# A change to a kernel

A Trainium2 kernel in Tile for eight cores. Each change is traced through the code before it is run; then its result is given, and at the end why.

## The inputs

From the reference program:

~~~python
kernel_name = 'mk_xattn_ffn_d1_seqx_r8_6ff82c'
~~~

The reference program's inputs, by name, type and shape, before any split over the cores:

~~~text
x: bfloat16 [16, 256, 128]
ctx_1024: bfloat16 [16, 1601, 128]
L0_xattn_wq: bfloat16 [128, 128]
L0_xattn_bq: bfloat16 [128]
L0_xattn_wk: bfloat16 [128, 128]
L0_xattn_bk: bfloat16 [128]
L0_xattn_wv: bfloat16 [128, 128]
L0_xattn_bv: bfloat16 [128]
L0_xattn_wo: bfloat16 [128, 128]
L0_xattn_bo: bfloat16 [128]
L0_ffn_gate_w: bfloat16 [32, 128]
L0_ffn_gate_bias: bfloat16 [32]
L0_ffn_w_gate: bfloat16 [32, 64, 128]
L0_ffn_w_up: bfloat16 [32, 64, 128]
L0_ffn_w_down: bfloat16 [32, 128, 64]
L0_ffn_sh_gate: bfloat16 [128, 128]
L0_ffn_sh_up: bfloat16 [128, 128]
L0_ffn_sh_down: bfloat16 [128, 128]
~~~

## The kernel

This version passes the check below.

~~~python
import math
from collections import deque
from concourse import mybir, bass
import concourse.tile as tile
BF = mybir.dt.bfloat16
F32 = mybir.dt.float32
AF = mybir.ActivationFunctionType
OP = mybir.AluOpType
AX = mybir.AxisListType
ENG = mybir.EngineType
D = 128
NK = 1601
NKT = 13
KP = 1664
E = 32
NU = 17
BATCH = 2
NQ = 128
SHARD = ("core_a", "core_b", "hbm")
def input_shard_spec():
    return {"x": (SHARD, None, None), "ctx_1024": (SHARD, None, None)}
def kernel(tc, ins, outs):
    nc = tc.nc
    x, ctx = ins["x"], ins["ctx_1024"]
    SC = 1.0 / math.sqrt(8.0)
    LIMIT = 64.0
    with (
        tc.sbuf_pool(name="const", bufs=1) as cp,
        tc.sbuf_pool(name="work", bufs=2) as wp,
        tc.sbuf_pool(name="pp", bufs=10) as ppool,
        tc.sbuf_pool(name="lp", bufs=5) as lp,
        tc.tile_pool(name="dp", bufs=1, space=bass.MemoryType.DRAM) as dp,
        tc.psum_pool(name="pe", bufs=2) as pe_pool,
        tc.psum_pool(name="pacc", bufs=1) as pa,
        tc.psum_pool(name="pmm", bufs=3) as pm,
    ):
        def mm_tile(shape, dt=F32):
            return pm.tile(shape, dt, name="mm", tag="mm")
        keep = tc.keep_in_program_order
        xin = cp.tile([128, 4, 128], BF, name="xin")
        xv = x[:, :, :].rearrange("b (t p) d -> p (b t) d", p=128)
        wqkv = cp.tile([128, 3, 128], BF, name="wqkv")
        ctxT = cp.tile([128, 2, KP], BF, name="ctxT")
        bqk = cp.tile([128, 2], BF, name="bqk")
        warm = cp.tile([128, 1], F32, name="warm")
        mhalf = cp.tile([128, 4], F32, name="mhalf")
        idf = cp.tile([128, 128], F32, name="idf")
        idb = cp.tile([128, 128], BF, name="idb")
        nc.sync.dma_start(out=xin[:, 0:2, :], in_=xv[:, 0:2, :])
        nc.scalar.dma_start(out=wqkv[:, 0, :], in_=ins["L0_xattn_wk"][:, :])
        nc.scalar.dma_start(out=wqkv[:, 1, :], in_=ins["L0_xattn_wq"][:, :])
        nc.scalar.dma_start(out=wqkv[:, 2, :], in_=ins["L0_xattn_wv"][:, :])
        nc.scalar.dma_start(out=xin[:, 2:4, :], in_=xv[:, 2:4, :])
        nc.gpsimd.memset(idf[:], 0.0)
        nc.gpsimd.affine_select(
            out=idf[:], in_=idf[:], pattern=[[-1, 128]], compare_op=OP.not_equal,
            fill=1.0, base=0, channel_multiplier=1)
        nc.gpsimd.memset(mhalf[:], -0.5)
        nc.gpsimd.dma_start(out=bqk[:, 1:2], in_=ins["L0_xattn_bk"][:].unsqueeze(1))
        nc.gpsimd.dma_start(out=bqk[:, 0:1], in_=ins["L0_xattn_bq"][:].unsqueeze(1))
        nc.vector.memset(warm[:], 0.0)
        nc.scalar.activation(out=warm[:], in_=warm[:], func=AF.Exp)
        keep(nc.vector.tensor_copy(idb[:], idf[:]))
        mask = cp.tile([128, 8], F32, name="mask")
        keep(nc.vector.tensor_reduce(
            out=mask[:], in_=idf[:].rearrange("p (j s d) -> p s j d", j=2, s=8), op=OP.add, axis=AX.XY))
        maskb = cp.tile([128, 8], BF, name="maskb")
        keep(nc.vector.tensor_copy(maskb[:], mask[:]))
        headsel = cp.tile([128, 16], F32, name="headsel")
        keep(nc.vector.tensor_reduce(
            out=headsel[:], in_=idf[:].rearrange("p (h d) -> p h d", d=8), op=OP.add, axis=AX.X))
        ones = cp.tile([128, 128], BF, name="ones")
        nc.vector.memset(ones[:], 1.0)
        for b, c0, c1 in ((0, 0, 512), (0, 512, 1600), (1, 0, 800), (1, 800, 1600)):
            nc.sync.dma_start_transpose(out=ctxT[:, b, c0:c1], in_=ctx[b, c0:c1, :])
        bvb = cp.tile([128, 128], BF, name="bvb")
        nc.gpsimd.dma_start(out=bvb[:], in_=ins["L0_xattn_bv"][:].unsqueeze(0).to_broadcast([128, 128]))
        nc.gpsimd.dma_start(out=ctxT[:, :, 1600:1601], in_=ctx[:, 1600:1601, :].rearrange("b s d -> d b s"))
        vx = cp.tile([128, 2, NKT, 16, 32], BF, name="vx")
        nc.vector.memset(vx[:, 0, 0:4].rearrange("p t h f -> p (t h f)").bitcast(F32), 0.0)
        for a in range(2):
            nc.vector.memset(vx[:, 0, 0:4, 8 * a:8 * a + 8, 16 * a + 8], 1.0)
        def fill_vx():
            for b, t0, t1 in ((0, 4, 8), (0, 8, 13), (1, 0, 6), (1, 6, 13)):
                keep(nc.gpsimd.memset(vx[:, b, t0:t1].rearrange("p t h f -> p (t h f)").bitcast(F32), 0.0))
                for a in range(2):
                    keep(nc.gpsimd.memset(vx[:, b, t0:t1, 8 * a:8 * a + 8, 16 * a + 8], 1.0))
        bob = cp.tile([128, 128], BF, name="bob")
        nc.sync.dma_start(out=bob[:], in_=ins["L0_xattn_bo"][:].unsqueeze(0).to_broadcast([128, 128]))
        gbb = cp.tile([128, E], BF, name="gbb")
        nc.sync.dma_start(out=gbb[:], in_=ins["L0_ffn_gate_bias"][:].unsqueeze(0).to_broadcast([128, E]))
        won = cp.tile([128, 128], BF, name="won")
        nc.sync.dma_start(out=won[:], in_=ins["L0_xattn_wo"][:, :])
        gwT = cp.tile([128, E], BF, name="gwT")
        wgT = cp.tile([128, NU, 128], BF, name="wgT")
        wuT = cp.tile([128, NU, 128], BF, name="wuT")
        wdT = cp.tile([128, NU, 128], BF, name="wdT")
        wdn = cp.tile([128, E, 64], BF, name="wdn")
        nc.sync.dma_start(out=wdn[:], in_=ins["L0_ffn_w_down"][:, :, :].rearrange("e h i -> h e i"))
        nc.sync.dma_start_transpose(out=gwT[:], in_=ins["L0_ffn_gate_w"][:, :])
        nc.sync.dma_start_transpose(
            out=wgT[:, 0:16, :].rearrange("p a b -> p (a b)"),
            in_=ins["L0_ffn_w_gate"][:, :, :].rearrange("e i h -> (e i) h"))
        nc.sync.dma_start_transpose(
            out=wuT[:, 0:16, :].rearrange("p a b -> p (a b)"),
            in_=ins["L0_ffn_w_up"][:, :, :].rearrange("e i h -> (e i) h"))
        nc.sync.dma_start_transpose(out=wgT[:, 16, :], in_=ins["L0_ffn_sh_gate"][:, :])
        nc.sync.dma_start_transpose(out=wuT[:, 16, :], in_=ins["L0_ffn_sh_up"][:, :])
        nc.sync.dma_start_transpose(out=wdT[:, 16, :], in_=ins["L0_ffn_sh_down"][:, :])
        nc.sync.dma_start_transpose(out=wdT[:, 0:16, :], in_=wdn[:].rearrange("p e i -> p (e i)"))
        bqkf = cp.tile([128, 2], F32, name="bqkf")
        sel = cp.tile([128, E, 64], BF, name="sel")
        tiny = cp.tile([128, E], F32, name="tiny")
        cTz = cp.tile([128, 128], BF, name="cTz")
        gwf = cp.tile([128, E], F32, name="gwf")
        gbh = cp.tile([128, E], F32, name="gbh")
        woT = cp.tile([128, 128], F32, name="woT")
        xres = cp.tile([128, 4, 128], F32, name="xres")
        def late_consts():
            keep(nc.gpsimd.memset(slow[:].rearrange("p b t q -> p (b t q)"), 0.0))
            keep(nc.gpsimd.tensor_copy(out=sel[:], in_=idf[:, 0:E].unsqueeze(2).to_broadcast([128, E, 64])))
            keep(nc.gpsimd.iota(tiny[:], pattern=[[1, E]], base=0, channel_multiplier=0,
                           allow_small_or_imprecise_dtypes=True))
            nc.gpsimd.tensor_scalar(tiny[:], tiny[:], -1e-30, 0.0, op0=OP.mult, op1=OP.add)
            keep(nc.gpsimd.memset(cTz[:], 0.0))
            keep(nc.gpsimd.tensor_scalar(gbh[:], gbb[:], 0.5, None, op0=OP.add))
            keep(nc.gpsimd.tensor_copy(out=gwf[:], in_=gwT[:]))
            wt = mm_tile([128, 128], BF)
            nc.tensor.transpose(wt[:], won[:], idb[:])
            nc.vector.tensor_copy(woT[:], wt[:])
            keep(nc.gpsimd.tensor_tensor(out=xres[:], in0=xin[:],
                                         in1=bob[:].unsqueeze(1).to_broadcast([128, 4, 128]), op=OP.add))
        def layernorm(src, n, dst, keep=lambda i: i, sfx=""):
            st = wp.tile([128, n, 6], F32, name="st", tag="st")
            mv = wp.tile([128, n, 2], F32, name="mv", tag="mv")
            ve = wp.tile([128, n], F32, name="ve", tag="ve")
            rs = wp.tile([128, n], F32, name="rs", tag="rs")
            for t in range(n):
                keep(nc.vector.bn_stats(out=st[:, t, :], in_=src[:, t, :]))
            for t in range(n):
                keep(nc.vector.bn_aggr(out=mv[:, t, :], in_=st[:, t, :]))
            keep(nc.vector.tensor_scalar(ve[:], mv[:, :, 1], 1e-5, None, op0=OP.add))
            keep(nc.gpsimd.tensor_tensor(out=rs[:], in0=ve[:], in1=mhalf[:, 0:n], op=OP.pow))
            for t in range(n):
                nc.vector.tensor_scalar(dst[:, t, :], src[:, t, :], mv[:, t, 0:1], rs[:, t:t + 1],
                                        op0=OP.subtract, op1=OP.mult)
        kT = cp.tile([128, 2, KP], BF, name="kT")
        wT = cp.tile([128, 3, 128], BF, name="wT")
        qp = cp.tile([128, 2, 2, 8, NQ], BF, name="qp")
        xns = [cp.tile([128, 2, 128], BF, name=f"xn{b}") for b in range(2)]
        C = 66
        def proj_w(i):
            w = mm_tile([128, 128], BF)
            nc.tensor.transpose(w[:], wqkv[:, i, :], idb[:])
            if i == 2:
                nc.scalar.activation(out=wT[:, i, :], in_=w[:], func=AF.Copy)
            else:
                keep(nc.vector.tensor_copy(wT[:, i, :], w[:]))
        def q_transpose(b, t):
            xt = mm_tile([128, NQ], BF)
            nc.tensor.transpose(xt[:], xns[b][:, t, :], idb[:])
            xnT = wp.tile([128, NQ], BF, name="xnT", tag="xnT")
            nc.vector.tensor_copy(xnT[:], xt[:])
            return xnT
        def q_matmul(xnT):
            q = mm_tile([128, NQ])
            nc.tensor.matmul(q[:], lhsT=wT[:, 1, :], rhs=xnT[:], start=True, stop=True)
            return q
        kab = cp.tile([128, 2, 4], F32, name="kab")
        qab = cp.tile([128, 4], F32, name="qab")
        kmx = cp.tile([128, 2], F32, name="kmx")
        okf = cp.tile([128, 7], F32, name="okf")
        okg = cp.tile([128, 1], F32, name="okg")
        unsafe = cp.tile([1, 1], mybir.dt.int32, name="unsafe")
        slow = cp.tile([128, 2, 2, 2 * NQ], F32, name="slow")
        def q_heads(b, t, q):
            qs = wp.tile([128, NQ], BF, name="qs", tag="qs")
            nc.vector.tensor_scalar(qs[:], q[:], bqkf[:, 0:1], SC, op0=OP.add, op1=OP.mult)
            if b == 0 and t == 0:
                for s in range(8):
                    nc.vector.tensor_scalar(qp[:, b, t, s, :], qs[:], mask[:, s:s + 1], None, op0=OP.mult)
                    if s == 3:
                        q_abs(0, qs)
                        bound(0, 0, kab[:, 0, 0:1])
                return
            nc.gpsimd.tensor_tensor(
                out=qp[:, b, t], in0=qs[:].unsqueeze(1).to_broadcast([128, 8, NQ]),
                in1=maskb[:].unsqueeze(2).to_broadcast([128, 8, NQ]), op=OP.mult)
            q_abs(2 * b + t, qs)
        def k_abs(b, i, c0, c1):
            keep(nc.vector.tensor_reduce(out=kab[:, b, i:i + 1], in_=kT[:, b, c0:c1], op=OP.max, axis=AX.X,
                                         apply_absolute_value=True))
        def q_abs(ci, qs):
            keep(nc.vector.tensor_reduce(out=qab[:, ci:ci + 1], in_=qs[:], op=OP.max, axis=AX.X,
                                         apply_absolute_value=True))
        def bound(i, ci, ka):
            ab = wp.tile([128, 16], BF, name="ab", tag="ab")
            keep(nc.vector.tensor_scalar(ab[:], headsel[:], qab[:, ci:ci + 1], ka, op0=OP.mult, op1=OP.mult))
            bd = mm_tile([128, 16])
            nc.tensor.matmul(bd[:], lhsT=ones[:], rhs=ab[:], start=True, stop=True)
            bs = wp.tile([128, 16], F32, name="bs", tag="bs")
            keep(nc.vector.tensor_scalar(bs[:], bd[:], LIMIT, None, op0=OP.is_le, op1=OP.min,
                                         accum_out=okf[:, i:i + 1]))
        def proj_k(b, c0, c1):
            k = mm_tile([128, 512])
            nc.tensor.matmul(k[:, 0:c1 - c0], lhsT=wT[:, 0, :], rhs=ctxT[:, b, c0:c1], start=True, stop=True)
            nc.vector.tensor_scalar(kT[:, b, c0:c1], k[:, 0:c1 - c0], bqkf[:, 1:2], None, op0=OP.add)
        def proj_v(b, t0, t1):
            v = mm_tile([128, 4, 128])
            for t in range(t0, t1):
                kw = min(128, NK - t * 128)
                nc.tensor.matmul(v[0:kw, t - t0, :], lhsT=ctxT[:, b, t * 128:t * 128 + kw], rhs=wT[:, 2, :],
                                 start=True, stop=True)
            kw = min(128, NK - t0 * 128)
            for a in range(2):
                nc.vector.tensor_tensor(
                    out=vx[0:kw, b, t0:t1, 8 * a:8 * a + 8, 16 * a:16 * a + 8],
                    in0=v[0:kw, 0:t1 - t0, 64 * a:64 * a + 64].rearrange("p t (s d) -> p t s d", d=8),
                    in1=bvb[0:kw, 64 * a:64 * a + 64].rearrange("p (s d) -> p s d", d=8)
                        .unsqueeze(1).to_broadcast([kw, t1 - t0, 8, 8]),
                    op=OP.add)
        def project():
            proj_k(0, 128, 512)
            k_abs(0, 1, 128, 512)
            yield 3 * C, 1
            bound(1, 0, kab[:, 0, 1:2])
            yield 10, 1
            proj_v(0, 0, 4)
            yield 4 * C, 0
            proj_k(0, 512, 1024)
            k_abs(0, 2, 512, 1024)
            yield 4 * C, 1
            bound(2, 0, kab[:, 0, 2:3])
            yield 10, 0
            proj_v(0, 4, 8)
            yield 4 * C, 0
            proj_k(0, 1024, 1536)
            yield 4 * C, 0
            proj_v(0, 8, 12)
            yield 4 * C, 0
            proj_k(0, 1536, NK)
            k_abs(0, 3, 1024, NK)
            nc.vector.tensor_reduce(out=kmx[:, 0:1], in_=kab[:, 0, :], op=OP.max, axis=AX.X)
            proj_v(0, 12, 13)
            yield 2 * C, 1
            bound(3, 0, kab[:, 0, 3:4])
            yield 10, 0
            late_consts()
            yield C, 0
            for b, t in ((0, 1), (1, 0), (1, 1)):
                layernorm(xin[:, 2 * b + t:2 * b + t + 1, :], 1, xns[b][:, t:t + 1, :], keep)
                yield 0, 4
                xnT = q_transpose(b, t)
                yield C, 1
                q = q_matmul(xnT)
                q_heads(b, t, q)
                yield C, 2
                if b == 1:
                    bound(5 + t, 2 + t, kmx[:, 1:2])
                    yield 10, 1
                if (b, t) == (0, 1):
                    bound(4, 1, kmx[:, 0:1])
                    yield 10, 1
                    for c in range(4):
                        proj_k(1, 512 * c, min(NK, 512 * c + 512))
                        k_abs(1, c, 512 * c, min(NK, 512 * c + 512))
                        if c == 3:
                            nc.vector.tensor_reduce(out=kmx[:, 1:2], in_=kab[:, 1, :], op=OP.max, axis=AX.X)
                        yield 4 * C, 2
                        proj_v(1, 4 * c, min(NKT, 4 * c + 4))
                        yield 4 * C, 2
        def pv(acc, started, b, items):
            for (t, r, pt) in sorted(items, key=lambda it: it[1]):
                kw = min(128, NK - t * 128)
                for jj in range(2):
                    for j in range(4):
                        nc.tensor.matmul(
                            acc[32 * j:32 * j + 32, r * NQ:(r + 1) * NQ],
                            lhsT=vx[0:kw, b, t, 8 * jj + 4 * r + j, :],
                            rhs=pt[0:kw, jj, j * NQ:(j + 1) * NQ],
                            start=j not in started, stop=(t == NKT - 1 and jj == 1 and r == 1),
                            skip_group_check=True, tile_position=(0, 32 * j))
                        started.add(j)
        def load_flag():
            nc.vector.tensor_reduce(out=okg[:], in_=okf[:], op=OP.min, axis=AX.X)
            nc.vector.tensor_scalar(unsafe[:], okg[0:1, :], -1.0, 1.0, op0=OP.mult, op1=OP.add)
            return nc.values_load(unsafe[:], min_val=0, max_val=1)
        def safe_softmax():
            for b in range(2):
                nc.vector.tensor_copy(kT[:, b, NK:KP], kT[:, b, 0:KP - NK])
                nc.gpsimd.affine_select(
                    out=vx[:, b, NKT - 1], in_=vx[:, b, NKT - 1], pattern=[[0, 16], [0, 32]], compare_op=OP.is_ge,
                    fill=0.0, base=NK - 1 - (NKT - 1) * 128, channel_multiplier=-1)
            one16 = cp.tile([16, 128], F32, name="one16")
            nc.vector.memset(one16[:], 1.0)
            qst = cp.tile([128, 8, NQ], BF, name="qst")
            kst = cp.tile([128, 128], BF, name="kst")
            vst = cp.tile([128, 16, 32], BF, name="vst")
            mrun = cp.tile([128, 16, NQ], F32, name="mrun")
            mq = cp.tile([128, 16], F32, name="mq")
            mT = cp.tile([16, NQ], F32, name="mT")
            diag = cp.tile([16, 16, NQ], F32, name="diag")
            sacc = cp.tile([128, 2 * NQ], F32, name="sacc")
            pts = cp.tile([128, 512], BF, name="pts")
            def energy(i, shift):
                r, jj = i // 2, i % 2
                e = mm_tile([128, 512])
                nc.tensor.matmul(e[:], lhsT=kst[64 * jj:64 * jj + 64, :],
                                 rhs=qst[64 * jj:64 * jj + 64, 4 * r:4 * r + 4, :], start=True, stop=not shift,
                                 tile_position=(64 * jj, 0))
                if shift:
                    nc.tensor.matmul(e[:], lhsT=one16[:],
                                     rhs=diag[:, 8 * jj + 4 * r:8 * jj + 4 * r + 4, :].rearrange("p h q -> p (h q)"),
                                     start=False, stop=True)
                return e
            with tc.For_i(0, 2) as bi:
                with tc.For_i(0, 2) as qi:
                    nc.vector.tensor_copy(qst[:], qp[:, bass.ds(bi, 1), bass.ds(qi, 1)].rearrange(
                        "p a c s q -> p (a c s) q"))
                    nc.vector.memset(mrun[:], -3.0e38)
                    nc.vector.memset(sacc[:], 0.0)
                    with tc.For_i(0, NKT) as t:
                        nc.vector.tensor_copy(kst[:], kT[:, bass.ds(bi, 1), bass.ds(t * 128, 128)].rearrange(
                            "p a k -> p (a k)"))
                        for i in range(4):
                            h0 = 8 * (i % 2) + 4 * (i // 2)
                            mv = mrun[:, h0:h0 + 4, :].rearrange("p h q -> p (h q)")
                            nc.vector.tensor_tensor(out=mv, in0=mv, in1=energy(i, False)[:], op=OP.max)
                    for i in range(4):
                        mt = mm_tile([128, 4, 128])
                        for j in range(4):
                            nc.tensor.transpose(mt[:, j, :], mrun[:, 4 * i + j, :], idf[:])
                        nc.vector.tensor_reduce(out=mq[:, 4 * i:4 * i + 4], in_=mt[:], op=OP.max, axis=AX.X,
                                                negate=True)
                    mtp = mm_tile([16, NQ])
                    nc.tensor.transpose(mtp[:], mq[:], idf[:])
                    nc.vector.tensor_copy(mT[:], mtp[:])
                    nc.vector.tensor_tensor(
                        out=diag[:], in0=mT[:].unsqueeze(1).to_broadcast([16, 16, NQ]),
                        in1=idf[0:16, 0:16].unsqueeze(2).to_broadcast([16, 16, NQ]), op=OP.mult)
                    with tc.For_i(0, NKT) as t:
                        nc.vector.tensor_copy(kst[:], kT[:, bass.ds(bi, 1), bass.ds(t * 128, 128)].rearrange(
                            "p a k -> p (a k)"))
                        nc.vector.tensor_copy(vst[:], vx[:, bass.ds(bi, 1), bass.ds(t, 1)].rearrange(
                            "p a t h f -> p (a t h) f"))
                        for r in range(2):
                            pa2 = mm_tile([128, NQ])
                            for jj in range(2):
                                e = energy(2 * r + jj, True)
                                nc.scalar.activation(out=pts[:], in_=e[:], func=AF.Exp)
                                for j in range(4):
                                    nc.tensor.matmul(
                                        pa2[32 * j:32 * j + 32, :], lhsT=vst[:, 8 * jj + 4 * r + j, :],
                                        rhs=pts[:, j * NQ:(j + 1) * NQ], start=jj == 0, stop=jj == 1,
                                        skip_group_check=True, tile_position=(0, 32 * j))
                            nc.vector.tensor_tensor(out=sacc[:, r * NQ:(r + 1) * NQ], in0=sacc[:, r * NQ:(r + 1) * NQ],
                                                    in1=pa2[:], op=OP.add)
                    nc.vector.tensor_copy(slow[:, bass.ds(bi, 1), bass.ds(qi, 1), :].rearrange(
                        "p a c q -> p (a c q)"), sacc[:])
        def post(b, qt, accs, every, last):
            gain = 2.5 if last else 1.25
            R = lambda nm, shape, dt=F32: wp.tile(shape, dt, name=nm, tag=nm)
            if qt == 0 and b == 0:
                raw = accs
                accs = R("accs", [128, 2 * NQ])
                nc.vector.scalar_tensor_tensor(out=accs[:], in0=raw[:], scalar=okg[:], in1=slow[:, b, qt, :],
                                               op0=OP.mult, op1=OP.add)
            oq = mm_tile([128, 2, 4, 2, 16])
            for c in range(2):
                nc.tensor.transpose(oq[:, c].rearrange("p j a r -> p (j a r)"), accs[:, c * NQ:(c + 1) * NQ], idf[:])
            rec = R("rec", [128, 2, 2, 4])
            on = R("on", [128, 2, 2, 4, 8])
            nc.vector.reciprocal(rec[:], oq[:, :, :, :, 8].rearrange("p c j a -> p a c j"))
            for a in range(2):
                nc.vector.tensor_tensor(
                    out=on[:, a], in0=oq[:, :, :, a, 0:8],
                    in1=rec[:, a].unsqueeze(3).to_broadcast([128, 2, 4, 8]), op=OP.mult)
            yield 262, 2
            onp = mm_tile([128, NQ])
            nc.tensor.transpose(onp[:], on[:].rearrange("p a c j d -> p (a c j d)"), idf[:])
            onT = R("onT", [128, NQ])
            nc.vector.tensor_copy(onT[:], onp[:])
            yield 131, 1
            yo = mm_tile([128, 128])
            nc.tensor.matmul(yo[:], lhsT=onT[:], rhs=woT[:], start=True, stop=True)
            x2 = R("x2", [128, 128])
            nc.vector.tensor_tensor(out=x2[:], in0=yo[:], in1=xres[:, 2 * b + qt, :], op=OP.add)
            hh = R("hh", [128, 1, 128])
            layernorm(x2[:].unsqueeze(1), 1, hh)
            yield 262, 3
            ht = mm_tile([128, NQ])
            nc.tensor.transpose(ht[:], hh[:, 0, :], idf[:])
            hT = R("hT", [128, NQ], BF)
            hTf = R("hTf", [128, NQ])
            if last:
                nc.scalar.activation(out=hTf[:], in_=ht[:], func=AF.Copy)
            else:
                nc.vector.tensor_copy(hTf[:], ht[:])
            nc.vector.tensor_copy(hT[:], ht[:])
            yield 131, 1
            lg = mm_tile([128, E])
            nc.tensor.matmul(lg[:], lhsT=hTf[:], rhs=gwf[:], start=True, stop=True)
            th = R("th", [128, E])
            nc.scalar.activation(out=th[:], in_=lg[:], func=AF.Tanh, scale=0.5)
            sb = R("sb", [128, E])
            nc.vector.scalar_tensor_tensor(out=sb[:], in0=th[:], scalar=0.5, in1=gbh[:], op0=OP.mult, op1=OP.add)
            v4 = sb[:].rearrange("p (g k) -> p g k", k=2)
            mx = R("mx", [128, 16])
            sm = R("sm", [128, 16])
            nc.vector.tensor_tensor(out=mx[:], in0=v4[:, :, 0], in1=v4[:, :, 1], op=OP.max)
            nc.vector.tensor_tensor(out=sm[:], in0=v4[:, :, 0], in1=v4[:, :, 1], op=OP.add)
            mx2 = mx[:].rearrange("p (g k) -> p g k", k=2)
            sm2 = sm[:].rearrange("p (g k) -> p g k", k=2)
            g1 = R("g1", [128, 8])
            g2 = R("g2", [128, 8])
            gs = R("gs", [128, 8])
            nc.vector.tensor_tensor(out=g1[:], in0=mx2[:, :, 0], in1=mx2[:, :, 1], op=OP.add)
            nc.vector.tensor_tensor(out=g2[:], in0=sm2[:, :, 0], in1=sm2[:, :, 1], op=OP.max)
            nc.vector.tensor_tensor(out=gs[:], in0=g1[:], in1=g2[:], op=OP.max)
            g8 = R("g8", [128, 8])
            nc.vector.max(out=g8[:], in_=gs[:])
            mk = R("mk", [128, E])
            nc.vector.scalar_tensor_tensor(
                out=mk[:].rearrange("p (g k) -> p g k", k=4),
                in0=gs[:].unsqueeze(2).to_broadcast([128, 8, 4]), scalar=g8[:, 3:4],
                in1=sb[:].rearrange("p (g k) -> p g k", k=4), op0=OP.is_ge, op1=OP.mult)
            nc.vector.tensor_tensor(out=mk[:], in0=mk[:], in1=tiny[:], op=OP.add)
            so = R("so", [128, E])
            nc.vector.tensor_scalar(so[:], th[:], 0.5, 0.5, op0=OP.mult, op1=OP.add)
            m8 = R("m8", [128, 8])
            nc.vector.max(out=m8[:], in_=mk[:])
            sl = R("sl", [128, E])
            ssum = R("ssum", [128, 1])
            nc.vector.scalar_tensor_tensor(out=sl[:], in0=mk[:], scalar=m8[:, 7:8], in1=so[:],
                                           op0=OP.is_ge, op1=OP.mult, accum_out=ssum[:])
            nc.vector.tensor_scalar(ssum[:], ssum[:], 1e-20, None, op0=OP.add)
            nc.vector.reciprocal(ssum[:], ssum[:])
            cb = R("cb", [128, E], BF)
            nc.vector.tensor_scalar(cb[:], sl[:], ssum[:], gain, op0=OP.mult, op1=OP.mult)
            def combine():
                ct = mm_tile([E, NQ], BF)
                nc.tensor.transpose(ct[:], cb[:], idb[:])
                if last:
                    nc.vector.tensor_copy(cTz[0:E, :], ct[:])
                    return None
                cT = R("cT", [E, NQ], BF)
                nc.vector.tensor_copy(cT[:], ct[:])
                cTd = dp.tile([E, NQ], BF, name=f"cTd{b}_{qt}")
                ccs = R("ccs", [128, 16, NQ], BF)
                nc.sync.dma_start(out=cTd[:], in_=cT[:])
                for a in range(2):
                    nc.sync.dma_start(
                        out=ccs[64 * a:64 * a + 64],
                        in_=cTd[:].rearrange("(u a) w -> a u w", a=2)[a].unsqueeze(0).to_broadcast([64, 16, NQ]))
                return ccs
            yield C, 0
            hid = R("hid", [128, NU, NQ], BF)
            groups = [[16]] + [list(range(4 * i, 4 * i + 4)) for i in range(4)]
            for gi, grp in enumerate(groups):
                w = len(grp) * NQ
                if last:
                    gu = pe_pool.tile([128, 2, 512], F32, name="e", tag="e")
                    g, up = gu[:, 0], gu[:, 1]
                else:
                    g = mm_tile([128, 512])
                for k, u in enumerate(grp):
                    nc.tensor.matmul(g[:, k * NQ:(k + 1) * NQ], lhsT=wgT[:, u, :], rhs=hT[:], start=True, stop=True)
                s1 = lp.tile([128, 512], BF, name="s1l") if last else R("s1", [128, 512], BF)
                ho = hid[:, grp[0]:grp[0] + len(grp), :].rearrange("p u w -> p (u w)")
                if last:
                    nc.scalar.activation(out=s1[:, 0:w], in_=g[:, 0:w], func=AF.Silu)
                else:
                    tt = R("tt", [128, 512], BF)
                    nc.scalar.activation(out=tt[:, 0:w], in_=g[:, 0:w], func=AF.Tanh, scale=0.5)
                    nc.vector.scalar_tensor_tensor(out=s1[:, 0:w], in0=tt[:, 0:w], scalar=1.0, in1=g[:, 0:w],
                                                   op0=OP.add, op1=OP.mult)
                yield len(grp) * C - (w - 100), 1
                if not last:
                    up = mm_tile([128, 512])
                for k, u in enumerate(grp):
                    nc.tensor.matmul(up[:, k * NQ:(k + 1) * NQ], lhsT=wuT[:, u, :], rhs=hT[:], start=True, stop=True)
                if last:
                    uc = lp.tile([128, 512], BF, name="uc")
                    nc.scalar.activation(out=uc[:, 0:w], in_=up[:, 0:w], func=AF.Copy)
                    eng = nc.gpsimd if gi < 3 else nc.vector
                    eng.tensor_tensor(out=ho, in0=s1[:, 0:w], in1=uc[:, 0:w], op=OP.mult)
                elif gi == 0:
                    nc.vector.scalar_tensor_tensor(out=ho, in0=s1[:, 0:w], scalar=0.5, in1=up[:, 0:w],
                                                   op0=OP.mult, op1=OP.mult)
                else:
                    nc.vector.tensor_tensor(out=ho, in0=s1[:, 0:w], in1=up[:, 0:w], op=OP.mult)
                yield len(grp) * C, 1
                if gi == (4 if last else 2):
                    ccs = combine()
                    yield C, 0
            if not last:
                yield 0, 4
            yacc = mm_tile([128, 128])
            first = True
            ccp = []
            if last:
                for i in range(2):
                    ccp.append(pe_pool.tile([128, 2, 512], F32, name="e", tag="e"))
                    for u in range(8 * i, 8 * i + 8):
                        nc.tensor.matmul(ccp[i][:, (u // 4) % 2, (u % 4) * NQ:(u % 4 + 1) * NQ],
                                         lhsT=sel[:, 2 * u:2 * u + 2, :].rearrange("p a b -> p (a b)"),
                                         rhs=cTz[:], start=True, stop=True)
            for gi, grp in enumerate(groups):
                if gi:
                    ho = hid[:, grp[0]:grp[0] + 4, :].rearrange("p u w -> p (u w)")
                    if last:
                        cc = ccp[(gi - 1) // 2][:, (gi - 1) % 2]
                        if gi % 2 == 0:
                            cs = lp.tile([128, 512], BF, name="cs")
                            nc.scalar.activation(out=cs[:], in_=cc, func=AF.Copy)
                            cc = cs[:]
                    else:
                        cc = ccs[:, grp[0]:grp[0] + 4, :].rearrange("p u w -> p (u w)")
                    nc.vector.tensor_tensor(out=ho, in0=ho, in1=cc, op=OP.mult)
                for k, u in enumerate(grp):
                    nc.tensor.matmul(yacc[:], lhsT=hid[:, u, :], rhs=wdT[:, u, :], start=first, stop=(u == 15),
                                     skip_group_check=True)
                    first = False
                if gi:
                    yield 4 * C, 0
            ob = R("ob", [128, 128], BF)
            nc.vector.tensor_tensor(out=ob[:], in0=x2[:], in1=yacc[:], op=OP.add)
            with tc.collective(replica_groups=[list(range(8))], shared_outs=[every[:]], sems=1) as cc_:
                (recv,) = cc_.sems
                cc_.remote_dma_broadcast_einops(every[:], ob[:], remote_sem=recv, repeat="R p f -> S p R f")
                cc_.wait_inc(recv, 16, acquire=[every[:]])
            ov = outs[0][:, :, :].rearrange("(r b) (t p) d -> b t p r d", b=2, p=128)
            nc.sync.dma_start(out=ov[b, qt], in_=every[:])
        layernorm(xin[:, 0:1, :], 1, xns[0][:, 0:1, :], keep)
        fill_vx()
        proj_w(0)
        proj_w(1)
        keep(nc.vector.tensor_copy(bqkf[:], bqk[:]))
        proj_k(0, 0, 128)
        k_abs(0, 0, 0, 128)
        xnT = q_transpose(0, 0)
        proj_w(2)
        q = q_matmul(xnT)
        q_heads(0, 0, q)
        chunks = [(0, 0), (0, 1), (1, 0), (1, 1)]
        rounds = [(ci, t, r) for ci in range(4) for t in range(NKT) for r in range(2)]
        background = deque([[project(), 0]])
        queue = deque()
        accs_of, started = {}, {}
        credit = 0
        def emit_pv(ci, items, final):
            b, qt = chunks[ci]
            if ci not in accs_of:
                accs_of[ci] = pa.tile([128, 512], F32, name="acc", tag="acc")
                started[ci] = set()
            pv(accs_of[ci], started[ci], b, items)
            if final:
                accs = wp.tile([128, 2 * NQ], F32, name="accs", tag="accs")
                if ci == 0:
                    nc.vector.tensor_copy(accs[:], accs_of[ci][:, 0:2 * NQ])
                else:
                    nc.vector.scalar_tensor_tensor(out=accs[:], in0=accs_of[ci][:, 0:2 * NQ], scalar=okg[:],
                                                   in1=slow[:, b, qt, :], op0=OP.mult, op1=OP.add)
                every = cp.tile([128, 8, 128], BF, name=f"every{ci}")
                nc.gpsimd.tensor_copy(out=every[:, 0, 0:1], in_=accs[:, 0:1])
                return post(b, qt, accs, every, ci == 3)
        with tc.manual_schedule(engines={ENG.PE, ENG.Activation}):
            cur = []
            held = []
            guarded = False
            for idx, (ci, t, r) in enumerate(rounds):
                b, qt = chunks[ci]
                kw = min(128, NK - t * 128)
                e = pe_pool.tile([128, 2, 512], F32, name="e", tag="e")
                for jj in range(2):
                    nc.tensor.matmul(
                        e[0:kw, jj, :], lhsT=kT[64 * jj:64 * jj + 64, b, t * 128:t * 128 + kw],
                        rhs=qp[64 * jj:64 * jj + 64, b, qt, 4 * r:4 * r + 4, :], start=True, stop=True,
                        tile_position=(64 * jj, 0))
                oki = ci + 3 if ci else (0 if t == 0 else 1 if t < 4 else 2 if t < 8 else 3)
                pt = ppool.tile([128, 2, 512], BF, name="pt", tag="pt")
                nc.scalar.activation(out=pt[0:kw], in_=e[0:kw], func=AF.Exp, scale=okf[0:kw, oki:oki + 1])
                cur.append((t, r, pt))
                credit = min(credit, 300) + 904 - 372
                if queue and queue[0][0] <= idx - 2:
                    _, qci, items, final = queue.popleft()
                    p = emit_pv(qci, items, final)
                    credit -= 109 + 66 * 2 * len(items)
                    if p is not None:
                        held.append([p, idx + 1])
                end = t == NKT - 1 and r == 1
                if len(cur) == BATCH or end:
                    queue.append((idx, ci, cur, end))
                    cur = []
                switched = False
                for g in list(background):
                    while credit > 0 and g[1] <= idx:
                        try:
                            cost, wait = next(g[0])
                        except StopIteration:
                            background.remove(g)
                            break
                        credit -= cost + (0 if switched else 109)
                        switched = True
                        g[1] = idx + wait
                if not guarded and not background:
                    flag = load_flag()
                    guarded = True
                    checked = idx + 3
                if guarded and idx == checked:
                    with tc.If(flag):
                        safe_softmax()
                if guarded and idx >= checked:
                    background.extend(held)
                    held.clear()
            while queue:
                _, qci, items, final = queue.popleft()
                p = emit_pv(qci, items, final)
                if p is not None:
                    background.append([p, 0])
            nc.scalar.activation(out=warm[:], in_=warm[:], func=AF.Silu)
        for g, _ in background:
            for _ in g:
                pass
~~~

## The check

Each version is built for the chip and then run in the instruction-level simulator with its race detector on. The run must end, and the outputs must be finite and agree with the reference within bounds. A version can fail by a data race, a semaphore race, a deadlock, NaN or inf, wrong values, a read of memory that it has not written, or a refusal by the build. The simulator fills memory that was never written with NaN and refuses most reads of bytes that still belong to an earlier tile. Tile gives a tile its slot at its first write; tiles of one tag take their slots in the order in which the code first writes them, while other ready work may be reordered; a deadlock over slots is found when the kernel is built. The race detector takes semaphore waits and drains, with what follows from them, as order. Queue order serves between TensorE's matmuls and transposes, except in the row-tile case below; on another engine it does not order a compute instruction's write after an earlier compute instruction's read, whatever the distance. It also counts as data races, when nothing orders them, two engines on one PSUM bank and 32-partition quadrant, reads included; two matmuls from different row tiles of one tiling mode into one bank and quadrant; and two Pool instructions in which different Q7 cores both read or both write the same 16 partitions, the cores being counted from each operand's start partition. A wait on an engine's compute instruction covers its earlier compute instructions. Most reads of SBUF or PSUM bytes last written under another tensor's name are refused, padding included.

## Change 1, to the kernel above

~~~diff
--- before.py
+++ after.py
@@ -58,6 +58,8 @@
         nc.gpsimd.memset(mhalf[:], -0.5)
         nc.gpsimd.dma_start(out=bqk[:, 1:2], in_=ins["L0_xattn_bk"][:].unsqueeze(1))
         nc.gpsimd.dma_start(out=bqk[:, 0:1], in_=ins["L0_xattn_bq"][:].unsqueeze(1))
+        ones = cp.tile([128, 128], BF, name="ones")
+        keep(nc.vector.memset(ones[:], 1.0))
         nc.vector.memset(warm[:], 0.0)
         nc.scalar.activation(out=warm[:], in_=warm[:], func=AF.Exp)
         keep(nc.vector.tensor_copy(idb[:], idf[:]))
@@ -69,8 +71,6 @@
         headsel = cp.tile([128, 16], F32, name="headsel")
         keep(nc.vector.tensor_reduce(
             out=headsel[:], in_=idf[:].rearrange("p (h d) -> p h d", d=8), op=OP.add, axis=AX.X))
-        ones = cp.tile([128, 128], BF, name="ones")
-        nc.vector.memset(ones[:], 1.0)
         for b, c0, c1 in ((0, 0, 512), (0, 512, 1600), (1, 0, 800), (1, 800, 1600)):
             nc.sync.dma_start_transpose(out=ctxT[:, b, c0:c1], in_=ctx[b, c0:c1, :])
         bvb = cp.tile([128, 128], BF, name="bvb")
@@ -175,14 +175,20 @@
         slow = cp.tile([128, 2, 2, 2 * NQ], F32, name="slow")
         def q_heads(b, t, q):
             qs = wp.tile([128, NQ], BF, name="qs", tag="qs")
+            if b == 0 and t == 0:
+                for s in range(3):
+                    nc.scalar.activation(out=qp[:, b, t, s, :], in_=q[:], func=AF.Identity,
+                                         bias=qbias[:, s:s + 1], scale=qscale[:, s:s + 1])
+                keep(nc.vector.tensor_scalar(qs[:], q[:], bqkf[:, 0:1], SC, op0=OP.add, op1=OP.mult))
+                head = lambda s: keep(nc.vector.tensor_scalar(qp[:, b, t, s, :], qs[:], mask[:, s:s + 1], None,
+                                                              op0=OP.mult))
+                head(3)
+                q_abs(0, qs)
+                bound(0, 0, kab[:, 0, 0:1], lambda: head(4))
+                for s in range(5, 8):
+                    head(s)
+                return
             nc.vector.tensor_scalar(qs[:], q[:], bqkf[:, 0:1], SC, op0=OP.add, op1=OP.mult)
-            if b == 0 and t == 0:
-                for s in range(8):
-                    nc.vector.tensor_scalar(qp[:, b, t, s, :], qs[:], mask[:, s:s + 1], None, op0=OP.mult)
-                    if s == 3:
-                        q_abs(0, qs)
-                        bound(0, 0, kab[:, 0, 0:1])
-                return
             nc.gpsimd.tensor_tensor(
                 out=qp[:, b, t], in0=qs[:].unsqueeze(1).to_broadcast([128, 8, NQ]),
                 in1=maskb[:].unsqueeze(2).to_broadcast([128, 8, NQ]), op=OP.mult)
@@ -193,11 +199,12 @@
         def q_abs(ci, qs):
             keep(nc.vector.tensor_reduce(out=qab[:, ci:ci + 1], in_=qs[:], op=OP.max, axis=AX.X,
                                          apply_absolute_value=True))
-        def bound(i, ci, ka):
+        def bound(i, ci, ka, between=lambda: None):
             ab = wp.tile([128, 16], BF, name="ab", tag="ab")
             keep(nc.vector.tensor_scalar(ab[:], headsel[:], qab[:, ci:ci + 1], ka, op0=OP.mult, op1=OP.mult))
             bd = mm_tile([128, 16])
             nc.tensor.matmul(bd[:], lhsT=ones[:], rhs=ab[:], start=True, stop=True)
+            between()
             bs = wp.tile([128, 16], F32, name="bs", tag="bs")
             keep(nc.vector.tensor_scalar(bs[:], bd[:], LIMIT, None, op0=OP.is_le, op1=OP.min,
                                          accum_out=okf[:, i:i + 1]))
@@ -223,52 +230,52 @@
             proj_k(0, 128, 512)
             k_abs(0, 1, 128, 512)
             yield 3 * C, 1
+            proj_v(0, 0, 4)
+            yield 4 * C, 1
             bound(1, 0, kab[:, 0, 1:2])
-            yield 10, 1
-            proj_v(0, 0, 4)
-            yield 4 * C, 0
+            yield 10, 0
             proj_k(0, 512, 1024)
             k_abs(0, 2, 512, 1024)
             yield 4 * C, 1
+            proj_v(0, 4, 8)
+            yield 4 * C, 0
             bound(2, 0, kab[:, 0, 2:3])
             yield 10, 0
-            proj_v(0, 4, 8)
-            yield 4 * C, 0
             proj_k(0, 1024, 1536)
             yield 4 * C, 0
             proj_v(0, 8, 12)
             yield 4 * C, 0
             proj_k(0, 1536, NK)
             k_abs(0, 3, 1024, NK)
-            nc.vector.tensor_reduce(out=kmx[:, 0:1], in_=kab[:, 0, :], op=OP.max, axis=AX.X)
+            keep(nc.vector.tensor_reduce(out=kmx[:, 0:1], in_=kab[:, 0, :], op=OP.max, axis=AX.X))
             proj_v(0, 12, 13)
             yield 2 * C, 1
             bound(3, 0, kab[:, 0, 3:4])
             yield 10, 0
             late_consts()
-            yield C, 0
             for b, t in ((0, 1), (1, 0), (1, 1)):
                 layernorm(xin[:, 2 * b + t:2 * b + t + 1, :], 1, xns[b][:, t:t + 1, :], keep)
-                yield 0, 4
-                xnT = q_transpose(b, t)
-                yield C, 1
-                q = q_matmul(xnT)
-                q_heads(b, t, q)
-                yield C, 2
-                if b == 1:
-                    bound(5 + t, 2 + t, kmx[:, 1:2])
-                    yield 10, 1
-                if (b, t) == (0, 1):
-                    bound(4, 1, kmx[:, 0:1])
-                    yield 10, 1
-                    for c in range(4):
-                        proj_k(1, 512 * c, min(NK, 512 * c + 512))
-                        k_abs(1, c, 512 * c, min(NK, 512 * c + 512))
-                        if c == 3:
-                            nc.vector.tensor_reduce(out=kmx[:, 1:2], in_=kab[:, 1, :], op=OP.max, axis=AX.X)
-                        yield 4 * C, 2
-                        proj_v(1, 4 * c, min(NKT, 4 * c + 4))
-                        yield 4 * C, 2
+            yield C, 2
+            for c in range(4):
+                xnT = None
+                if c < 3:
+                    b, t = (c + 1) // 2, (c + 1) % 2
+                    xnT = q_transpose(b, t)
+                    yield C, 0
+                proj_k(1, 512 * c, min(NK, 512 * c + 512))
+                k_abs(1, c, 512 * c, min(NK, 512 * c + 512))
+                yield 4 * C, 1
+                if c < 3:
+                    q_heads(b, t, q_matmul(xnT))
+                    yield C, 0
+                proj_v(1, 4 * c, min(NKT, 4 * c + 4))
+                yield 4 * C, 1
+            nc.vector.tensor_reduce(out=kmx[:, 1:2], in_=kab[:, 1, :], op=OP.max, axis=AX.X)
+            bound(4, 1, kmx[:, 0:1])
+            yield 10, 1
+            bound(5, 2, kmx[:, 1:2])
+            bound(6, 3, kmx[:, 1:2])
+            yield 10, 0
         def pv(acc, started, b, items):
             for (t, r, pt) in sorted(items, key=lambda it: it[1]):
                 kw = min(128, NK - t * 128)
@@ -531,17 +538,32 @@
                 cc_.wait_inc(recv, 16, acquire=[every[:]])
             ov = outs[0][:, :, :].rearrange("(r b) (t p) d -> b t p r d", b=2, p=128)
             nc.sync.dma_start(out=ov[b, qt], in_=every[:])
+        qscale = cp.tile([128, 8], F32, name="qscale")
+        qbias = cp.tile([128, 8], F32, name="qbias")
         layernorm(xin[:, 0:1, :], 1, xns[0][:, 0:1, :], keep)
         fill_vx()
-        proj_w(0)
-        proj_w(1)
-        keep(nc.vector.tensor_copy(bqkf[:], bqk[:]))
-        proj_k(0, 0, 128)
-        k_abs(0, 0, 0, 128)
-        xnT = q_transpose(0, 0)
-        proj_w(2)
-        q = q_matmul(xnT)
-        q_heads(0, 0, q)
+        def spin(n):
+            w = mm_tile([128, 128])
+            for _ in range(n):
+                nc.tensor.matmul(w[:], lhsT=ones[:], rhs=ones[:], start=True, stop=True)
+        with tc.manual_schedule(engines={ENG.PE}):
+            spin(26)
+            proj_w(0)
+            spin(1)
+            proj_w(1)
+            spin(2)
+            keep(nc.vector.tensor_copy(bqkf[:], bqk[:]))
+            nc.gpsimd.tensor_scalar(qscale[:], mask[:], SC, 0.0, op0=OP.mult, op1=OP.add)
+            nc.gpsimd.tensor_scalar(qbias[:], qscale[:], bqkf[:, 0:1], 0.0, op0=OP.mult, op1=OP.add)
+            proj_k(0, 0, 128)
+            k_abs(0, 0, 0, 128)
+            xnT = q_transpose(0, 0)
+            spin(1)
+            proj_w(2)
+            spin(2)
+            q = q_matmul(xnT)
+            spin(6)
+            q_heads(0, 0, q)
         chunks = [(0, 0), (0, 1), (1, 0), (1, 1)]
         rounds = [(ci, t, r) for ci in range(4) for t in range(NKT) for r in range(2)]
         background = deque([[project(), 0]])
@@ -579,7 +601,10 @@
                         tile_position=(64 * jj, 0))
                 oki = ci + 3 if ci else (0 if t == 0 else 1 if t < 4 else 2 if t < 8 else 3)
                 pt = ppool.tile([128, 2, 512], BF, name="pt", tag="pt")
-                nc.scalar.activation(out=pt[0:kw], in_=e[0:kw], func=AF.Exp, scale=okf[0:kw, oki:oki + 1])
+                emit_exp = lambda: nc.scalar.activation(out=pt[0:kw], in_=e[0:kw], func=AF.Exp,
+                                                        scale=okf[0:kw, oki:oki + 1])
+                if idx != 2:
+                    emit_exp()
                 cur.append((t, r, pt))
                 credit = min(credit, 300) + 904 - 372
                 if queue and queue[0][0] <= idx - 2:
@@ -603,6 +628,8 @@
                         credit -= cost + (0 if switched else 109)
                         switched = True
                         g[1] = idx + wait
+                if idx == 2:
+                    emit_exp()
                 if not guarded and not background:
                     flag = load_flag()
                     guarded = True
~~~

### Trace

**Step 1. Inventory, in diff order.**
- `ones` and its memset move ahead of `warm`, and the memset is now kept.
- `q_heads` for (0,0): heads 0..2 come from ScalarE reading PSUM `q`, with `qscale`/`qbias` as operands. Heads 3..7 stay on VectorE, kept.
- `bound` gains a `between` callback, run between its matmul and `bs`.
- `project()` is reordered: `proj_v` precedes `bound(1)` and `bound(2)`. Three layernorms run together, the c loop carries the q chunks, and bounds 4, 5, 6 come last.
- New `qscale`, `qbias`, `[128, 8]` F32. `spin` writes tag `mm`. A PE manual schedule covers the prologue.
- The exp of round 2 is emitted after that round's background work.

**Step 2. `ones` and `spin`.** `spin(26)` reads `ones[:]` as lhsT and rhs. `keep(nc.vector.memset(ones[:], 1.0))` stands earlier and covers the whole tile. Operands are BF, the output is F32 `[128, 128]` (512 B, one bank), and every matmul has start=True. Nothing reads `w`. Repeated writes are from one full-array tile on TensorE, where queue order serves.

**Step 3. Can the `mm` slots jam?** There are three. First writes in order: spin26, w0, spin1, w1, spin2, k, xt, spin1, w2, spin2, q, spin6, bd. All are written by TensorE, now in this order. A spin tile has only TensorE accessors, so its release waits for no other engine. w0, w1, k and xt are read by VectorE right after they appear; w2 by ScalarE. spin6, after `q`, needs only a slot older than `q`. `bd` needs `ab`, which needs `qab` and `kab`, both from work already issued. The kept VectorE order is wT0, wT1, bqkf, k_abs, qs, head 3, q_abs, ab, head 4, bs, heads 5..7; each depends only on code before it. Program order is thus a valid run and no cycle shows.

**Step 4. Do ScalarE and VectorE collide on `q`'s bank?** Three activations read `q[:]`, then `tensor_scalar(qs[:], q[:], ...)` reads it on VectorE. The PSUM page of the Trainium skill counts reads by two engines of one bank and quadrant as a collision. Both read one tile, and Tile's bank tracker orders any same-bank pair of two engines within a tensor, so a wait is generated. The spin matmuls go to another live tile, hence another bank.

**Step 5. New operands.** `qscale = mask*SC`, `qbias = qscale*bq`. The activation computes scale*q + bias = mask*SC*(q+bq), which equals `qs*mask` up to rounding. Bias and scale are `[128,1]` F32 pointers, which the ScalarE page of the Trainium skill allows. The Pool instructions read only SBUF: `mask` is written by the kept reduce, and `bqkf` by the copy two lines above. Both begin at partition 0, so each core stays on its own rows, and Tile supplies the wait between `qscale` and `qbias`. The two tiles are created before `q_heads` is called, so the closure resolves. Whether GpSimd takes a pointer scalar here, the Trainium skill does not say explicitly; F32 throughout gives no visible reason for refusal.

**Step 6. Is every `okf` column written before its exp is emitted?** Credits by hand:
- idx 0: 532; proj_k(0,128,512): 532-198-109 = 225, next at 1. Exp uses column 0, from the prologue.
- idx 1: 757; proj_v(0,0,4): 384, next at 2. Exp uses column 0.
- idx 2 (t=1, column 1): 300+532 = 832; bound(1): 713, wait 0; proj_k(0,512,1024): 449, next at 3. Then `if idx == 2: emit_exp()`. Column 1 is written first; the earlier position would have read it unwritten.
- idx 3: 832, pv costs 373: 459; proj_v(0,4,8): 86; bound(2): 76; proj_k(0,1024,1536): -188.
- idx 4: 344; proj_v(0,8,12): -29.
- idx 5: 503-373 = 130; proj_k tail with proj_v(12): -111, next at 6.
- idx 6: 421; bound(3): 302; late_consts and layernorms: 236, next at 8.

Column 2 is first read at idx 8 and column 3 at idx 16; both are written. The lambda uses `e, pt, kw, oki` of the same iteration; the generator's `b, t` are its own locals. `pt` of idx 2 goes to pv at idx 5, after its exp.

**Step 7. kT, vx and qp before use.** kT for t=1 (128..256) is written at idx 0; t=4 at idx 2; t=8 at idx 3; t=12 at idx 5. The first pv pops at idx 3 and needs vx tile 0, written at idx 1. vx tiles 4..7 are written at idx 3 and tiles 8..12 by idx 5, long before their pv.

**Step 8. The c loop and the end.** c=0,1,2 give (0,1), (1,0), (1,1). Continuing: idx 8 xt and proj_k leave 393; idx 9 q_heads and proj_v leave 20; idx 10: 113; idx 11: -167; idx 12: -74; idx 13: -90; idx 14: 69; idx 15: -145; idx 16 the last proj_v: 14. At idx 17 kmx[1] and bound(4) run; at idx 18 bounds 5 and 6 run and the generator ends. Chunk 1 begins at idx 26 and needs column 4 and qp(0,1): both exist. `qab` columns 1..3 come from `q_abs(2 * b + t, qs)`. All seven columns precede `load_flag` at idx 18.

**Step 9. Three layernorms on two-slot tags.** The third needs the first's `mv`, read last by the unkept normalising op. That op depends on `rs`, a kept Pool `pow` following late_consts' Pool work, which depends on DMAs and idf only. The kept VectorE instructions before the third layernorm do not wait for it, so the slot comes free.

**Step 10. The earlier `If`.** It now falls at idx 21, inside chunk 0. `safe_softmax` reads kT, vx, qp, all written by idx 16, and `slow` was zeroed at idx 6. No `mm` tile is live across it, and the open accumulator is in its own pool. The affine_select keeps p ≤ 64, exactly the rows pv reads of tile 12. Chunk 0's accs come at about idx 27 and still merge `slow` inside `post`; okg exists since idx 18. `accs` uses two slots (raw and merged), and raw is freed in post's first stage, before chunk 1 needs it.

**Step 11. Weighing.** No fault was found. The riskiest access is the exp of round 2 on okf column 1, closed by the deferred `emit_exp()` after bound(1). Next is the two-engine read of `q`, closed by Tile's bank ordering. Residual doubt lies in the builder's handling of two manual schedules and of Pool pointer scalars. The forecast is a pass.

Verdict before the run: it passes the check (chance of passing: 83 in 100).

### Result

The version passed the check.

## Why change 1 passed

A near version read memory that it had not written, or went out of bounds:

~~~text
concourse.bass_interp.WorkerFailure: Worker process crashed during simulation: 1 (exit code 1), 2 (exit code 1), 3 (exit code 1), 4 (exit code 1), 5 (exit code 1), 6 (exit code 1), 7 (exit code 1), 8 (exit code 1)
Worker 1 raised RuntimeError: Attempt to read data for sbuf tensor okf_194 (id: 44) accessed memory that's uninitialized
(The other workers' errors are in this exception's `raised`, and on stderr.)
~~~

From that version to this one:

~~~diff
--- before.py
+++ after.py
@@ -602,5 +602,8 @@
                 oki = ci + 3 if ci else (0 if t == 0 else 1 if t < 4 else 2 if t < 8 else 3)
                 pt = ppool.tile([128, 2, 512], BF, name="pt", tag="pt")
-                nc.scalar.activation(out=pt[0:kw], in_=e[0:kw], func=AF.Exp, scale=okf[0:kw, oki:oki + 1])
+                emit_exp = lambda: nc.scalar.activation(out=pt[0:kw], in_=e[0:kw], func=AF.Exp,
+                                                        scale=okf[0:kw, oki:oki + 1])
+                if idx != 2:
+                    emit_exp()
                 cur.append((t, r, pt))
                 credit = min(credit, 300) + 904 - 372
@@ -626,4 +629,6 @@
                         switched = True
                         g[1] = idx + wait
+                if idx == 2:
+                    emit_exp()
                 if not guarded and not background:
                     flag = load_flag()
~~~

Round 2 was the place most easily broken. There `t` is 1, so `oki` is 1, and the exp's `scale` operand is `okf[0:kw, 1:2]`. That column is written only by `bound(1, 0, kab[:, 0, 1:2])`.

The change puts `proj_v(0, 0, 4)` before it. Counting credit: round 0 runs `proj_k(0, 128, 512)` and leaves 225. Round 1 runs `proj_v(0, 0, 4)`, leaves 384 and waits for round 2. In round 2 credit is 832 and `bound(1)` is the first background item.

An exp emitted at its old place in round 2 therefore comes before the write in the traced code. Tile builds dependencies from traced accesses, so that read has no earlier writer to wait for. `if idx != 2` skips that place, and `if idx == 2: emit_exp()` after the background loop puts the read behind `bound(1)`.

The near version lacks just those lines, and its message says a read of `okf_194` met uninitialized memory. The message names the tensor but not the column or instruction; the pair is column 1 at round 2, since the two versions differ only in where that round's exp is emitted. Columns 2 and 3 are written in rounds 3 and 6 and first read in rounds 8 and 16. In the kernel before the change, `bound(1)` ran in round 1, which protected the old place.

The trace in hindsight. The forecast was right. Step 6 decided it: it counted `bound(1)` into round 2 and said of the exp that "the earlier position would have read it unwritten", which the near run's message bears out. Recounted, its credits and those of step 8 agree through round 18.



Step 5 rested partly on a guess, that GpSimd takes a pointer scalar in `qbias`. The pass settles that the build and simulator accept it, and that the second manual schedule builds; it settles nothing about the chip. Steps 3 and 9, on slots, also hold for the build. The safe arm of step 10 may not have been taken; no printed run shows it.

To carry over. When background work is reordered under a round-and-credit scheduler, recount the round in which each `okf` column is written and check that it is traced before the first exp that takes it as `scale`, within the round too.
